# A change to a kernel

A Trainium2 kernel in Tile for eight cores. Each change is traced through the code before it is run; then its result is given, and at the end why.

## The inputs

From the reference program:

~~~python
kernel_name = 'mk_xattn_seq_d2_seqx_r4_e4fad8'
~~~

The reference program's inputs, by name, type and shape, before any split over the cores:

~~~text
x: bfloat16 [4, 512, 320]
ctx_2048: bfloat16 [4, 512, 512]
fside_S_0: bfloat16 [512]
L0_xattn_Wq: bfloat16 [320, 320]
L0_xattn_Wk: bfloat16 [320, 512]
L0_xattn_Wv: bfloat16 [320, 512]
L0_xattn_Wk_ip: bfloat16 [320, 512]
L0_xattn_Wv_ip: bfloat16 [320, 512]
L0_xattn_Wo: bfloat16 [320, 320]
L0_xattn_bo: bfloat16 [320]
L1_xattn_W_q: bfloat16 [320, 320]
L1_xattn_W_k: bfloat16 [512, 320]
L1_xattn_W_v: bfloat16 [512, 320]
L1_xattn_W_k_ip: bfloat16 [512, 320]
L1_xattn_W_v_ip: bfloat16 [512, 320]
L1_xattn_W_out: bfloat16 [320, 320]
L1_xattn_b_out: bfloat16 [320]
~~~

## The kernel

This version passes the check below.

~~~python
from concourse import mybir
import concourse.bass as bass
BF = mybir.dt.bfloat16
F32 = mybir.dt.float32
AF = mybir.ActivationFunctionType
ALU = mybir.AluOpType
AX = mybir.AxisListType
H, D, C, CC, S, L = 20, 16, 320, 512, 256, 512
TXT = 77
Z_LO, Z_HI = 1e-6, 1e14
G0 = (0, 128, 192)
def input_shard_spec():
    return {
        "x": (("core_a", "core_b"), "hbm", None),
        "ctx_2048": (("core_a", "core_b"), None, None),
        "fside_S_0": ("hbm",),
    }
class K:
    def __init__(self, tc, ins, outs):
        self.tc, self.nc, self.ins, self.outs = tc, tc.nc, ins, outs
        self._ev = 0
        self.fillers = []
    def ev(self, out, in_):
        self._ev += 1
        if self._ev % 2:
            self.nc.vector.tensor_copy(out, in_)
        else:
            self.nc.scalar.copy(out, in_)
    def rsqrt(self, a):
        self.nc.scalar.activation(a, a, AF.Ln)
        self.nc.scalar.activation(a, a, AF.Exp, scale=-0.5)
    def mmt(self, shape, dt=F32):
        return self.ps_mm.tile(shape, dt, name="mm", tag="mm")
    def t(self, shape, name, dt=BF):
        return self.cp.tile(shape, dt, name=name)
    def fill(self, n=1):
        for _ in range(n):
            if self.fillers:
                self.fillers.pop(0)()
    def load(self):
        nc, ins, t = self.nc, self.ins, self.t
        self.x = t([128, 2, 320], "x")
        self.ET = t([128, 4, 512], "ET")
        self.WkT, self.WkiT, self.WvT, self.WviT = (t([128, 4, 320], n) for n in ("WkT", "WkiT", "WvT", "WviT"))
        def rows(eng, name, w):
            a = t([64, 5, w], name)
            eng.dma_start(out=a[:], in_=ins[name].rearrange("(c p) e -> p c e", p=64))
            return a
        def crows(eng, name):
            a = t([128, 3, 320], name)
            src = ins[name]
            nc.gpsimd.memset(a[0:64, 2, :], 0.0)
            eng.dma_start(out=a[:, 0:2, :], in_=src[0:256, :].rearrange("(c p) e -> p c e", p=128))
            eng.dma_start(out=a[64:128, 2, :], in_=src[256:320, :])
            return a
        def erows(eng, name, w):
            a = t([128, 4, w], name)
            eng.dma_start(out=a[:, :, 0:320], in_=ins[name].rearrange("(c p) e -> p c e", p=128))
            return a
        sy, sc = nc.sync, nc.scalar
        sc.dma_start(out=self.x[:], in_=ins["x"][0].rearrange("(c p) e -> p c e", p=128))
        self.Wq = rows(sc, "L0_xattn_Wq", 320)
        sy.dma_start_transpose(out=self.ET[:], in_=ins["ctx_2048"][0])
        sy.dma_start_transpose(out=self.WkiT[:], in_=ins["L0_xattn_Wk_ip"][:, :])
        sy.dma_start_transpose(out=self.WkT[:], in_=ins["L0_xattn_Wk"][:, :])
        sy.dma_start_transpose(out=self.WviT[:], in_=ins["L0_xattn_Wv_ip"][:, :])
        sy.dma_start_transpose(out=self.WvT[:], in_=ins["L0_xattn_Wv"][:, :])
        self.WoT = t([128, 3, 320], "WoT")
        sy.dma_start_transpose(out=self.WoT[:, 0:2], in_=ins["L0_xattn_Wo"][:, 0:256])
        sy.dma_start_transpose(out=self.WoT[:, 2:3], in_=ins["L0_xattn_Wo"][:, 192:320])
        self.Wk1 = erows(sy, "L1_xattn_W_k", 320)
        self.Wq1 = crows(sy, "L1_xattn_W_q")
        self.Wv1 = erows(sy, "L1_xattn_W_v", 324)
        self.Wki1 = erows(sy, "L1_xattn_W_k_ip", 320)
        self.Wvi1 = erows(sy, "L1_xattn_W_v_ip", 320)
        self.Wo1 = crows(sy, "L1_xattn_W_out")
        self.bo = t([128, 3], "bo")
        self.brow = t([128, 320], "brow")
        nc.gpsimd.memset(self.brow[:], 0.0)
        self.fs = t([128, 2], "fs")
        sy.dma_start(out=self.bo[:, 0:2], in_=ins["L0_xattn_bo"][0:256].rearrange("(c p) -> p c", p=128))
        sy.dma_start(out=self.bo[:, 2:3], in_=ins["L0_xattn_bo"][192:320].rearrange("(c p) -> p c", p=128))
        sy.dma_start(out=self.brow[0:1, :], in_=ins["L0_xattn_bo"][:].unsqueeze(0))
        sy.dma_start(out=self.brow[1:2, :], in_=ins["L1_xattn_b_out"][:].unsqueeze(0))
        sy.dma_start(out=self.fs[:], in_=ins["fside_S_0"][:].rearrange("(c p) -> p c", p=128))
    def warm(self, n):
        junk = self.ps_pv.tile([128, 512], F32, name="pv", tag="pv")
        for _ in range(n):
            self.nc.tensor.matmul(junk[:], self.ones[:, 0:128], self.ones[:], start=True, stop=True)
    def consts(self):
        nc, cp = self.nc, self.cp
        g = nc.gpsimd
        self.id = cp.tile([128, 128], BF, name="ident")
        self.ones = ones = cp.tile([128, 512], BF, name="ones")
        nc.vector.memset(ones[:], 1.0)
        g.affine_select(out=self.id[:], in_=ones[:, 0:128], pattern=[[-1, 128]], compare_op=ALU.is_equal,
                        fill=0.0, base=0, channel_multiplier=1)
        self.warm(9)
        bd = cp.tile([128, 3, 20], BF, name="bd")
        bd0 = cp.tile([128, 3, 20], BF, name="bd0")
        for k in range(3):
            g.affine_select(out=bd0[:, k], in_=ones[:, 0:20], pattern=[[-16, 20]], compare_op=ALU.is_ge,
                            fill=0.0, base=G0[k], channel_multiplier=1)
            g.affine_select(out=bd[:, k], in_=bd0[:, k], pattern=[[16, 20]], compare_op=ALU.is_ge,
                            fill=0.0, base=15 - G0[k], channel_multiplier=-1)
        g.memset(bd[0:64, 2], 0.0)
        self.bd = bd
        self.par = cp.tile([128, 2], F32, name="par")
        bv = bd[:, 0, 0:8].rearrange("p (a b) -> p b a", b=2)
        nc.vector.reduce_sum(self.par[:], bv, axis=AX.X)
        self.mt = cp.tile([128, 2], F32, name="mt")
        onef = cp.tile([128, 1], F32, name="onef")
        nc.vector.memset(onef[:], 1.0)
        g.affine_select(out=self.mt[:, 0:1], in_=onef[:], pattern=[[0, 1]], compare_op=ALU.is_ge,
                        fill=0.0, base=TXT - 1, channel_multiplier=-1)
        g.affine_select(out=self.mt[:, 1:2], in_=onef[:], pattern=[[0, 1]], compare_op=ALU.is_ge,
                        fill=0.0, base=-TXT, channel_multiplier=1)
        self.m508 = cp.tile([128, 1], F32, name="m508")
        g.affine_select(out=self.m508[:], in_=onef[:], pattern=[[0, 1]], compare_op=ALU.is_ge,
                        fill=0.0, base=123, channel_multiplier=-1)
        t = self.t
        self.ETz = t([128, 4, 512], "ETz")
        self.ETi = t([128, 4, 4], "ETi")
        self.xT = t([128, 2, 3, 128], "xT")
        self.WqT = t([128, 3, 320], "WqT")
        self.kT0 = t([128, 3, 512], "kT0")
        self.kT1 = t([128, 3, 512], "kT1")
        self.qbd0 = t([128, 2, 2, 3, 128], "qbd0")
        self.qbd1 = t([128, 2, 2, 3, 128], "qbd1")
        self.qT1 = t([128, 2, 3, 128], "qT1")
        self.V00 = t([128, 20, 34], "V00")
        self.V0 = t([128, 3, 20, 17], "V0")
        self.V1 = t([128, 4, 20, 21], "V1")
        self.U = t([128, 4, 512], "U")
        self.attn0 = t([128, 2, 320], "attn0")
        self.attn1 = t([128, 2, 320], "attn1")
        self.aT0 = t([128, 2, 3, 128], "aT0")
        self.aT1 = t([128, 2, 3, 128], "aT1")
        self.x1T = t([128, 2, 3, 128], "x1T")
        self.prob = t([128, 2, 128], "prob")
        g.memset(self.prob[:], 0.0)
        self.pT = t([128, 2, 128], "pT")
        self.o = [t([128, 322], f"o{k}") for k in range(2)]
        self.okt = t([128, 120], "okt", F32)
        self.flag = t([1, 1], "flag", mybir.dt.int32)
        self.rz0 = t([128, 2, 20, 2], "rz0", F32)
        self.raw = t([128, 2, 20, 22], "raw", F32)
        self.ipS = t([128, 2, 80], "ipS", F32)
        self.res = t([128, 2, 320], "res", F32)
        self.ripn = t([128, 4], "ripn", F32)
        self.En = t([128, 4, 4], "En")
        self.kib = t([128, 3, 20, 4], "kib")
        self.vib = t([128, 3, 20, 4], "vib")
        self.VW = t([128, 320], "VW")
        g.memset(self.VW[:], 0.0)
        nc.vector.memset(self.WqT[0:64, 2], 0.0)
        g.memset(self.V0[:, :, :, 16], 1.0)
        for k in range(2):
            g.tensor_copy(self.V00[:, :, 17 * k + 16], self.mt[:, k:k + 1].to_broadcast([128, 20]))
        g.memset(self.V1[:, 0:3, :, 16], 1.0)
        g.tensor_copy(self.V1[:, 3, :, 16], self.m508[:].to_broadcast([128, 20]))
    def wqT(self):
        nc = self.nc
        p = [self.mmt([128, 2, 320], BF), self.mmt([128, 320], BF)]
        for c in range(3):
            for r in range(5):
                o = (p[1] if c == 2 else p[0][:, c])[:, r * 64:(r + 1) * 64]
                nc.tensor.transpose(o, self.Wq[:, r, G0[c]:G0[c] + 128], self.id[0:64, 0:64])
        nc.vector.tensor_copy(self.WqT[:, 0:2], p[0][:])
        nc.scalar.copy(self.WqT[64:128, 2], p[1][64:128])
    def rowsT(self, src, o, eng):
        nc = self.nc
        p = self.mmt([128, 3, 128], BF)
        for g in range(3):
            nc.tensor.transpose(p[:, g, :], src[:, G0[g]:G0[g] + 128], self.id[:])
        eng(o, p[:])
    def q_proj(self, W, xT, qbd, qT=None):
        nc = self.nc
        p = self.mmt([128, 3, 128])
        for g in range(3):
            for kc in range(3):
                nc.tensor.matmul(p[:, g], W[:, kc, G0[g]:G0[g] + 128], xT[:, kc], start=kc == 0, stop=kc == 2)
        pf = p[:].rearrange("p g s -> p (g s)")
        nc.vector.tensor_tensor(qbd.rearrange("p h g s -> p h (g s)"), pf.unsqueeze(1).to_broadcast([128, 2, 384]),
                                self.par[:].unsqueeze(2).to_broadcast([128, 2, 384]), op=ALU.mult)
        if qT is not None:
            nc.scalar.copy(qT, p[:])
    def k0(self, g):
        nc = self.nc
        p = self.mmt([128, 512])
        for W, lo, hi in ((self.WkiT, TXT, 512), (self.WkT, 0, TXT)):
            for ec in range(4):
                nc.tensor.matmul(p[:, lo:hi], W[:, ec, G0[g]:G0[g] + 128], self.ET[:, ec, lo:hi], start=ec == 0, stop=ec == 3)
        nc.vector.tensor_copy(self.kT0[:, g], p[:])
    def k1(self, g):
        nc = self.nc
        p = self.mmt([128, 512])
        for ec in range(4):
            nc.tensor.matmul(p[:], self.Wk1[:, ec, G0[g]:G0[g] + 128], self.ET[:, ec, :], start=ec == 0, stop=ec == 3)
        nc.vector.tensor_copy(self.kT1[:, g], p[:])
    def v0(self, c, k):
        nc = self.nc
        p = self.mmt([128, 320])
        W = self.WviT if k else self.WvT
        for ec in range(4):
            nc.tensor.matmul(p[:], self.ET[:, ec, c * 128:(c + 1) * 128], W[:, ec, :], start=ec == 0, stop=ec == 3)
        pv = p[:].rearrange("p (h d) -> p h d", d=16)
        if c == 0:
            nc.vector.tensor_scalar(self.V00[:, :, 17 * k:17 * k + 16], pv, self.mt[:, k:k + 1], None, op0=ALU.mult)
        else:
            nc.vector.tensor_copy(self.V0[:, c - 1, :, 0:16], pv)
    def ip_tokens(self):
        nc, cp = self.nc, self.cp
        sq, sql, sqf = self.t([128, 4, 4], "sq"), self.t([128, 4, 4], "sql"), self.t([128, 4, 4], "sqf", F32)
        nc.vector.tensor_mul(sqf[:], self.ETi[:], self.ETi[:])
        nc.vector.tensor_copy(sq[:], sqf[:])
        nc.vector.tensor_sub(sql[:], sqf[:], sq[:])
        pn = self.mmt([128, 4])
        for k in range(8):
            nc.tensor.matmul(pn[:], self.ones[:, 0:128], (sq if k < 4 else sql)[:, k % 4, :], start=k == 0, stop=k == 7)
        nc.vector.tensor_scalar(self.ripn[:], pn[:], 1e-24, None, op0=ALU.max)
        self.rsqrt(self.ripn[:])
        nc.vector.tensor_scalar(self.ripn[:], self.ripn[:], 0.5, None, op0=ALU.mult)
    def gram(self, k):
        nc = self.nc
        p = self.mmt([128, 512])
        w = 512 - 128 * k
        for ec in range(4):
            nc.tensor.matmul(p[:, 0:w], self.ETz[:, ec, k * 128:(k + 1) * 128], self.ETz[:, ec, k * 128:512], start=ec == 0, stop=ec == 3)
        nc.vector.tensor_copy(self.U[:, k, k * 128:(k + 1) * 128], p[:, 0:128])
        if w > 128:
            nc.vector.tensor_scalar(self.U[:, k, (k + 1) * 128:512], p[:, 128:w], 2.0, None, op0=ALU.mult)
    def v1(self, c):
        nc = self.nc
        p = self.mmt([128, 324])
        for ec in range(4):
            nc.tensor.matmul(p[:], self.ETz[:, ec, c * 128:(c + 1) * 128], self.Wv1[:, ec, :], start=ec == 0, stop=ec == 3)
        nc.vector.tensor_copy(self.V1[:, c, :, 0:16], p[:, 0:320].rearrange("p (h d) -> p h d", d=16))
        nc.vector.tensor_tensor(self.En[:, c], p[:, 320:324], self.ripn[:], op=ALU.mult)
        nc.gpsimd.tensor_copy(self.V1[:, c, :, 17:21], self.En[:, c].unsqueeze(1).to_broadcast([128, 20, 4]))
    def ib(self, W, o):
        nc = self.nc
        p = self.mmt([128, 3, 4])
        for g in range(3):
            for ec in range(4):
                nc.tensor.matmul(p[:, g], W[:, ec, G0[g]:G0[g] + 128], self.ETi[:, ec, :], start=ec == 0, stop=ec == 3)
        nc.vector.tensor_tensor(o[:], p[:].unsqueeze(2).to_broadcast([128, 3, 20, 4]),
                                self.bd[:].unsqueeze(3).to_broadcast([128, 3, 20, 4]), op=ALU.mult)
    def vw(self):
        nc = self.nc
        p = self.mmt([128, 320])
        for g in range(3):
            nc.tensor.matmul(p[0:80], self.vib[:, g].rearrange("p h n -> p (h n)"), self.Wo1[:, g, :], start=g == 0, stop=g == 2)
        nc.vector.tensor_copy(self.VW[0:80], p[0:80])
    def scores(self, st, n, kT, qbd, guard=None):
        nc = self.nc
        P = self.wp.tile([128, 2, 2, 2, 256], BF, name="P", tag="P", bufs=9)
        for c2 in range(2):
            sc = self.ps_sc.tile([128, 2, 2, 256], F32, name="sc", tag="sc")
            for c in range(2):
                for i in range(2):
                    pr = 2 * n + i
                    g, j = (pr // 4, pr % 4) if pr < 8 else (2, pr - 6)
                    k0 = (c2 * 2 + c) * 128
                    nc.tensor.matmul(sc[:, i, c], kT[32 * j:32 * j + 32, g, k0:k0 + 128],
                                     qbd[32 * j:32 * j + 32, st, :, g, :], start=True, stop=guard is None, tile_position=(32 * j, 0))
                    if guard is not None:
                        nc.tensor.matmul(sc[:, i, c], guard[0][:, k0:k0 + 128], guard[1][:, 2 * pr:2 * pr + 2, :], start=False, stop=True)
            nc.scalar.activation(P[:, c2], sc[:], AF.Exp, scale=0.25)
        return P
    def pv0(self, st, n, P):
        nc = self.nc
        pv = self.ps_pv.tile([128, 4, 34], F32, name="pv", tag="pv")
        first = True
        for i in range(4):
            h = 4 * n + i
            for c in range(4):
                rhs = self.V00[:, h, :] if c == 0 else self.V0[:, c - 1, h, :]
                o = pv[:, i, :] if c == 0 else pv[:, i, 17:34]
                nc.tensor.matmul(o, P[:, c // 2, i // 2, c % 2, (i % 2) * 128:(i % 2) * 128 + 128], rhs, start=first, stop=(c == 3), skip_group_check=True)
                first = False
        pvv = pv[:].rearrange("p i (t d) -> p i t d", t=2)
        rz = self.rz0[:, st, 4 * n:4 * n + 4, :]
        nc.vector.reciprocal(rz, pvv[:, :, :, 16])
        tm = self.wp.tile([128, 4, 2, 16], F32, name="tm", tag="tm")
        nc.vector.tensor_tensor(tm[:], pvv[:, :, :, 0:16], rz.unsqueeze(3).to_broadcast([128, 4, 2, 16]), op=ALU.mult)
        av = self.attn0[:, st].rearrange("p (h d) -> p h d", d=16)[:, 4 * n:4 * n + 4, :]
        nc.vector.tensor_add(av, tm[:, :, 0, :], tm[:, :, 1, :])
    def mid_t(self, st):
        self.rowsT(self.attn0[:, st], self.aT0[:, st], self.nc.scalar.copy)
    def mid_a(self, st):
        nc = self.nc
        p = self.mmt([128, 3, 128])
        for g in range(3):
            for kc in range(3):
                nc.tensor.matmul(p[:, g], self.WoT[:, kc, G0[g]:G0[g] + 128], self.aT0[:, st, kc, :], start=kc == 0, stop=kc == 2)
        for g in range(3):
            nc.vector.scalar_tensor_tensor(self.x1T[:, st, g], p[:, g], self.bo[:, g:g + 1], self.xT[:, st, g], op0=ALU.add, op1=ALU.add)
    def mid_b(self, st):
        self.q_proj(self.Wq1, self.x1T[:, st], self.qbd1[:, st], self.qT1[:, st])
    def mid_c(self, st):
        nc = self.nc
        p = self.mmt([128, 3, 32])
        for g in range(3):
            nh = (8, 8, 4)[g]
            nc.tensor.matmul(p[:, g, 0:nh * 4], self.qT1[:, st, g, :],
                             self.kib[:, g, 8 * g:8 * g + nh, :].rearrange("p h n -> p (h n)"), start=True, stop=True)
        nc.vector.tensor_scalar(self.ipS[:, st], p[:].rearrange("p g n -> p (g n)")[:, 0:80], 0.25, None, op0=ALU.mult)
    def mid_d(self, st):
        nc = self.nc
        p = self.mmt([128, 320])
        for kc in range(3):
            nc.tensor.matmul(p[:], self.aT0[:, st, kc, :], self.WoT[:, kc, :], start=kc == 0, stop=False)
        nc.tensor.matmul(p[:], self.ones[:, 0:128], self.brow[:], start=False, stop=True)
        nc.vector.tensor_add(self.res[:, st], p[:], self.x[:, st])
    def ym(self, m, P, z):
        nc = self.nc
        y = self.mmt([128, 512])
        for k in range(m + 1):
            nc.tensor.matmul(y[:], self.U[:, k, m * 128:(m + 1) * 128], P[:, k // 2, :, k % 2, :], start=k == 0, stop=k == m)
        nc.vector.tensor_tensor(z[:, m].rearrange("p (i s) -> p i s", i=2), y[:].rearrange("p (i s) -> p i s", i=2), P[:, m // 2, :, m % 2, :], op=ALU.mult)
    def pv1(self, n, P):
        nc = self.nc
        pv = self.ps_pv.tile([128, 4, 22], F32, name="pv", tag="pv")
        first = True
        for i in range(4):
            for c in range(4):
                nc.tensor.matmul(pv[:, i, 0:21], P[:, c // 2, i // 2, c % 2, (i % 2) * 128:(i % 2) * 128 + 128], self.V1[:, c, 4 * n + i, :],
                                 start=first, stop=(c == 3), skip_group_check=True)
                first = False
        return pv
    def zadd(self, z, zp, a, b, k):
        self.nc.gpsimd.tensor_add(zp[:, k], z[:, a], z[:, b])
    def zsum(self, st, n, z, pv):
        nc = self.nc
        nz = z.shape[1]
        for i in range(4):
            for c in range(nz):
                nc.tensor.matmul(pv[:, i, 21:22], z[:, c, i * 128:(i + 1) * 128], self.ones[:, 0:1],
                                 start=False, stop=(c == nz - 1), skip_group_check=True)
        if nz < 4:
            nc.scalar.copy(self.raw[:, st, 4 * n:4 * n + 4, :], pv[:])
    def chain(self, st, h0, h1, n2raw=None):
        nc, wp = self.nc, self.wp
        nh = h1 - h0
        r = self.raw[:, st, h0:h1, :]
        t = lambda shape, name: wp.tile(shape, F32, name=name, tag=name + str(nh))
        rz, zf, n2, f = t([128, nh], "rz1"), t([128, nh], "zf"), t([128, nh], "n2"), t([128, nh, 4], "f")
        mx, sm = t([128, nh], "mx"), t([128, nh], "sm")
        bc = lambda a, n: a.unsqueeze(2).to_broadcast([128, nh, n])
        if n2raw is None:
            n2raw = r[:, :, 21]
        def s0():
            nc.vector.reciprocal(rz[:], r[:, :, 16])
            nc.vector.scalar_tensor_tensor(zf[:], r[:, :, 16], 1e-24, r[:, :, 16], op0=ALU.mult, op1=ALU.mult)
            at = self.attn1[:, st].rearrange("p (h d) -> p h d", d=16)[:, h0:h1, :]
            nc.vector.tensor_tensor(at, r[:, :, 0:16], bc(rz[:], 16), op=ALU.mult)
        def s1():
            nc.vector.tensor_tensor(n2[:], n2raw, zf[:], op=ALU.max)
            self.rsqrt(n2[:])
        def s2():
            nc.vector.tensor_tensor(f[:], r[:, :, 17:21], bc(n2[:], 4), op=ALU.mult)
            ips = self.ipS[:, st].rearrange("p (h n) -> p h n", n=4)[:, h0:h1, :]
            nc.vector.tensor_tensor(f[:], f[:], ips, op=ALU.add)
            nc.vector.reduce_max(mx[:], f[:], axis=AX.X)
            nc.vector.tensor_tensor(f[:], f[:], bc(mx[:], 4), op=ALU.subtract)
            nc.scalar.activation(f[:], f[:], AF.Exp)
        def s3():
            nc.vector.reduce_sum(sm[:], f[:], axis=AX.X)
            nc.vector.reciprocal(sm[:], sm[:])
            pr = self.prob[:, st, 0:80].rearrange("p (h n) -> p h n", n=4)[:, h0:h1, :]
            nc.vector.scalar_tensor_tensor(pr, f[:], self.fs[:, st:st + 1], bc(sm[:], 4), op0=ALU.mult, op1=ALU.mult)
        return [s0, s1, s2, s3]
    def final_t(self, st):
        nc = self.nc
        self.rowsT(self.attn1[:, st], self.aT1[:, st], nc.scalar.copy)
    def final_p(self, st):
        nc = self.nc
        p = self.mmt([128, 128], BF)
        nc.tensor.transpose(p[:], self.prob[:, st, :], self.id[:])
        nc.scalar.copy(self.pT[:, st], p[:])
    def final_o(self, st):
        self.po = p = self.mmt([128, 320])
        for kc in range(3):
            self.nc.tensor.matmul(p[:], self.aT1[:, st, kc, :], self.Wo1[:, kc, :], start=kc == 0, stop=False)
    def final(self, st):
        nc, p = self.nc, self.po
        nc.tensor.matmul(p[:], self.pT[:, st], self.VW[:], start=False, stop=True)
        nc.vector.tensor_add(self.o[st][:, 0:320], p[:], self.res[:, st])
    def exchange(self, st, w=320):
        tc, nc, cp = self.tc, self.nc, self.cp
        every = self.t([128, 8, w], f"every{st}{w}")
        with tc.collective(replica_groups=[list(range(8))], shared_outs=[every[:]], sems=1) as cc:
            (recv,) = cc.sems
            inc = cc.remote_dma_broadcast_einops(every[:], self.o[st][:, 0:w], remote_sem=recv, repeat="R p f -> S p R f")
            cc.wait_inc(recv, inc, acquire=[every[:]])
        ov = self.outs[0].rearrange("b (h s p) c -> p (b h) s c", h=2, s=2)
        for k in range(4):
            eng = (nc.sync, nc.scalar)[k % 2] if st else nc.sync
            eng.dma_start(out=ov[:, 2 * k:2 * k + 2, st], in_=every[:, 2 * k:2 * k + 2, 0:320])
        return every
    def check(self, z, lo, n, a, b):
        nc = self.nc
        ok = self.okt[:, lo:lo + n]
        nc.vector.tensor_scalar(ok, z, a, None, op0=ALU.is_ge)
        nc.vector.scalar_tensor_tensor(ok, z, b, ok, op0=ALU.is_le, op1=ALU.mult)
    def check0(self, st):
        self.check(self.rz0[:, st].rearrange("p h t -> p (h t)"), 40 * st, 40, 1.0 / Z_HI, 1.0 / Z_LO)
    def check1(self, st):
        self.check(self.raw[:, st, :, 16], 80 + 20 * st, 20, Z_LO, Z_HI)
    def check_all(self):
        nc = self.nc
        s = self.t([128, 1], "oksum", F32)
        nc.vector.reduce_sum(s[:], self.okt[:], axis=AX.X)
        nc.vector.tensor_copy(self.o[1][:, 320:322], s[:].to_broadcast([128, 2]))
    def verdict(self, every):
        nc = self.nc
        s = self.t([128, 1], "okall", F32)
        sb = self.t([128, 2], "okallb")
        nc.vector.reduce_sum(s[:], every[:, :, 320], axis=AX.X)
        nc.vector.tensor_scalar(s[:], s[:], 960.0, None, op0=ALU.is_equal)
        nc.vector.tensor_copy(sb[:], s[:].to_broadcast([128, 2]))
        p = self.mmt([1, 2])
        nc.tensor.matmul(p[:], self.ones[:, 0:1], sb[:], start=True, stop=True)
        nc.vector.tensor_scalar(self.flag[:], p[:, 0:1], 127.5, None, op0=ALU.is_lt)
    def guard_rows(self, st, kT, qbd, split, kill):
        nc, cp = self.nc, self.cp
        mx = self.wp.tile([128, 20, 2], F32, name="gmx", tag="gmx", bufs=1)
        for h in range(20):
            pr, hh = h // 2, h % 2
            g, j = (pr // 4, pr % 4) if pr < 8 else (2, pr - 6)
            p = self.mmt([128, 512])
            nc.tensor.matmul(p[:], qbd[32 * j:32 * j + 32, st, hh, g, :], kT[32 * j:32 * j + 32, g, :],
                             start=True, stop=True, tile_position=(32 * j, 0))
            nc.vector.reduce_max(mx[:, h, 0:1], p[:, 0:split], axis=AX.X)
            nc.vector.reduce_max(mx[:, h, 1:2], p[:, split:512], axis=AX.X)
        m4 = self.wp.tile([128, 20, 4], BF, name="gm4", tag="gm4", bufs=1)
        nc.vector.tensor_scalar(m4[:, :, 0:2], mx[:], -1.0, None, op0=ALU.mult)
        nc.vector.scalar_tensor_tensor(m4[:, :, 2:4], mx[:], -1.0, m4[:, :, 0:2], op0=ALU.mult, op1=ALU.subtract)
        if kill:
            nc.vector.memset(m4[:, :, 1], -1e30)
            nc.vector.memset(m4[:, :, 3], 0.0)
        rows = self.wp.tile([4, 20, 128], BF, name="grow", tag="grow", bufs=1)
        for h0 in range(0, 20, 4):
            p = self.mmt([4, 4, 128], BF)
            for i in range(4):
                nc.tensor.transpose(p[:, i], m4[:, h0 + i, :], self.id[:])
            nc.vector.tensor_copy(rows[:, h0:h0 + 4], p[:])
        mk = self.wp.tile([128, 4, 4], BF, name="gmk", tag="gmk", bufs=1)
        nc.vector.memset(mk[:], 0.0)
        for k in (0, 2):
            if kill:
                nc.vector.memset(mk[:, 0:3, k], 1.0)
                nc.vector.tensor_copy(mk[:, 3, k:k + 1], self.m508[:])
                nc.vector.tensor_scalar(mk[:, 3, k + 1:k + 2], self.m508[:], -1.0, 1.0, op0=ALU.mult, op1=ALU.add)
            else:
                nc.vector.memset(mk[:, 1:4, k + 1], 1.0)
                nc.vector.tensor_copy(mk[:, 0, k:k + 2], self.mt[:])
        ind = self.wp.tile([4, 512], BF, name="gind", tag="gind", bufs=1)
        p = self.mmt([4, 4, 128], BF)
        for c in range(4):
            nc.tensor.transpose(p[:, c], mk[:, c, :], self.id[:])
        nc.vector.tensor_copy(ind[:], p[:].rearrange("r c k -> r (c k)"))
        return ind, rows
    def guarded(self, st):
        gr = self.guard_rows(st, self.kT0, self.qbd0, TXT, False)
        for n in range(5):
            self.pv0(st, n, self.scores(st, n, self.kT0, self.qbd0, gr))
        self.mid_t(st)
        self.mid_a(st)
        self.mid_b(st)
        self.mid_c(st)
        self.mid_d(st)
        gr = self.guard_rows(st, self.kT1, self.qbd1, 508, True)
        for n in range(5):
            P = self.scores(st, n, self.kT1, self.qbd1, gr)
            z = self.wp.tile([128, 4, 512], BF, name="z", tag="z")
            for m in range(4):
                self.ym(m, P, z)
            pv = self.pv1(n, P)
            self.zsum(st, n, z, pv)
            self.nc.scalar.copy(self.raw[:, st, 4 * n:4 * n + 4, :], pv[:])
        for f in self.chain(st, 0, 20):
            f()
        self.final_t(st)
        self.final_p(st)
        self.final_o(st)
        self.final(st)
        self.exchange(st)
    def fallback(self):
        tc, nc = self.tc, self.nc
        fl = nc.values_load(self.flag[0:1, 0:1], min_val=0, max_val=1)
        with tc.If(fl != 0, preferred_fallthrough_block=False):
            self.guarded(0)
            self.guarded(1)
    def startup(self):
        nc = self.nc
        V = nc.vector.tensor_copy
        self.rowsT(self.x[:, 0], self.xT[:, 0], V)
        self.rowsT(self.x[:, 1], self.xT[:, 1], nc.scalar.copy)
        self.warm(4)
        self.wqT()
        self.warm(4)
        self.q_proj(self.WqT, self.xT[:, 0], self.qbd0[:, 0])
        self.warm(4)
        self.k0(0)
        g = nc.gpsimd
        g.tensor_copy(self.ETi[:], self.ET[:, :, 508:512])
        g.memset(self.ETz[:, :, 508:512], 0.0)
        g.tensor_copy(self.ETz[:, :, 0:508], self.ET[:, :, 0:508])
        g.tensor_copy(self.Wv1[:, :, 320:324], self.ETi[:])
        g.memset(self.WoT[0:64, 2], 0.0)
    def main(self):
        V = self.nc.vector.tensor_copy
        L0 = [(st, n) for st in range(2) for n in range(5)]
        P, R = {}, {}
        sc0 = lambda u: P.__setitem__(u, self.scores(*L0[u], self.kT0, self.qbd0))
        sc1 = lambda u: R.__setitem__(u, self.scores(*L0[u], self.kT1, self.qbd1))
        pv0 = lambda u: self.pv0(*L0[u], P.pop(u))
        k0, k1, v0, v1, G = self.k0, self.k1, self.v0, self.v1, self.gram
        sc0(0)
        k0(1)
        self.q_proj(self.WqT, self.xT[:, 1], self.qbd0[:, 1])
        sc0(1)
        v0(1, 1), v0(2, 1), k0(2)
        sc0(2)
        v0(3, 1), v0(0, 1), v0(0, 0)
        sc0(3)
        pv0(0), G(0), pv0(1)
        sc0(4)
        k1(0), pv0(2), G(1)
        sc0(5)
        pv0(3), k1(1), pv0(4)
        sc0(6)
        self.mid_t(0), k1(2), self.ip_tokens(), self.mid_a(0)
        sc0(7)
        pv0(5), G(2), self.mid_b(0), G(3)
        sc0(8)
        v1(0), v1(1), pv0(6)
        sc1(0)
        v1(2), v1(3), pv0(7)
        sc1(1)
        ib = self.ib
        late = {
            0: [lambda: sc0(9), lambda: pv0(8), lambda: ib(self.Wki1, self.kib), None],
            1: [lambda: sc1(2), lambda: pv0(9), lambda: ib(self.Wvi1, self.vib), lambda: self.mid_t(1)],
            2: [lambda: sc1(3), lambda: self.mid_a(1), self.vw, lambda: self.mid_c(0)],
            3: [lambda: sc1(4), lambda: self.mid_b(1), lambda: self.mid_d(0), None],
            4: [lambda: (sc1(5), self.check0(0), self.check0(1)), lambda: self.mid_c(1), lambda: self.mid_d(1), None],
        }
        prev = None
        cs = {}
        def zs():
            v, z, pv = prev
            self.zsum(*L0[v], z, pv)
        def st(v, k):
            if v in cs and k < len(cs[v]):
                cs[v][k]()
        for v in range(10):
            Pv = R.pop(v)
            j = late.get(v, [(lambda: sc1(v + 1)) if v < 9 else None, None, None, None])
            j = [f or (lambda: None) for f in j]
            z = self.wp.tile([128, 4, 512], BF, name="z", tag="z")
            zp = self.wp.tile([128, 2, 512], BF, name="zp", tag="zp") if v < 9 else None
            if v == 5:
                cs[5] = self.chain(0, 0, 20)
            if v == 9:
                cs[9] = self.chain(1, 0, 16)
            self.ym(3, Pv, z)
            j[0]()
            self.ym(0, Pv, z)
            if zp is not None:
                self.zadd(z, zp, 3, 0, 0)
            self.ym(2, Pv, z)
            if prev is not None:
                zs()
            j[1]()
            st(v, 0)
            st(v, 1)
            self.ym(1, Pv, z)
            if zp is not None:
                self.zadd(z, zp, 2, 1, 1)
                z = zp
            pv = self.pv1(L0[v][1], Pv)
            j[2]()
            j[3]()
            st(v, 2)
            st(v, 3)
            if v == 6:
                self.final_t(0)
                self.check1(0)
            if v == 7:
                self.final_p(0)
                self.final_o(0)
                self.final(0)
                self.exchange(0)
            prev = (v, z, pv)
        self.nc.scalar.copy(self.raw[:, 1, 16:20, 0:21], pv[:, :, 0:21])
        c = self.chain(1, 16, 20, pv[:, :, 21])
        c[0]()
        self.check1(1)
        zs()
        c[1]()
        self.final_t(1)
        self.check_all()
        c[2]()
        self.final_o(1)
        c[3]()
        self.final_p(1)
        self.final(1)
        self.verdict(self.exchange(1, 322))
    def run(self):
        tc = self.tc
        with tc.tile_pool(name="cp", bufs=1) as self.cp, tc.tile_pool(name="wp", bufs=4) as self.wp, \
             tc.tile_pool(name="psc", bufs=2, space=bass.MemoryType.PSUM) as self.ps_sc, \
             tc.tile_pool(name="ppv", bufs=1, space=bass.MemoryType.PSUM) as self.ps_pv, \
             tc.tile_pool(name="pmm", bufs=3, space=bass.MemoryType.PSUM) as self.ps_mm:
            self.nc.scalar.preload_act_table_set("natural_log_exp_and_others")
            with tc.manual_schedule(engines={mybir.EngineType.Pool, mybir.EngineType.PE}):
                self.consts()
                self.load()
                self.startup()
                self.main()
            self.fallback()
def kernel(tc, ins, outs):
    K(tc, ins, outs).run()
~~~

## The check

Each version is built for the chip and then run in the instruction-level simulator with its race detector on. The run must end, and the outputs must be finite and agree with the reference within bounds. A version can fail by a data race, a semaphore race, a deadlock, NaN or inf, wrong values, a read of memory that it has not written, or a refusal by the build. The simulator fills memory that was never written with NaN and refuses most reads of bytes that still belong to an earlier tile. Tile gives a tile its slot at its first write; tiles of one tag take their slots in the order in which the code first writes them, while other ready work may be reordered; a deadlock over slots is found when the kernel is built. The race detector takes semaphore waits and drains, with what follows from them, as order. Queue order serves between TensorE's matmuls and transposes, except in the row-tile case below; on another engine it does not order a compute instruction's write after an earlier compute instruction's read, whatever the distance. It also counts as data races, when nothing orders them, two engines on one PSUM bank and 32-partition quadrant, reads included; two matmuls from different row tiles of one tiling mode into one bank and quadrant; and two Pool instructions in which different Q7 cores both read or both write the same 16 partitions, the cores being counted from each operand's start partition. A wait on an engine's compute instruction covers its earlier compute instructions. Most reads of SBUF or PSUM bytes last written under another tensor's name are refused, padding included.

## Change 1, to the kernel above

~~~diff
--- before.py
+++ after.py
@@ -7,7 +7,7 @@
 AX = mybir.AxisListType
 H, D, C, CC, S, L = 20, 16, 320, 512, 256, 512
 TXT = 77
-Z_LO, Z_HI = 1e-6, 1e14
+Z_LO, Z_HI = 1e-6, 1e-4
 G0 = (0, 128, 192)
 def input_shard_spec():
     return {
~~~

### Trace

1. The diff has one hunk. `Z_LO, Z_HI = 1e-6, 1e14` becomes `1e-6, 1e-4`. The constants are used only in `check0` and `check1`, which write `okt`. From there the bytes go to `oksum`, `o[1][:, 320:322]`, `every` column 320, `flag` and the `tc.If`. No shape, tag or buffer changes.

2. `check0` now tests `rz0` against `1.0 / Z_HI` = 1e4 and 1e6. `rz0` is the reciprocal of a sum of 77 or 435 exponentials, of order 0.01 on ordinary inputs, so `is_ge` gives 0 and the product is 0. `check1` tests Z of order 500 against at most 1e-4 and also gives 0. The row sum falls from 40+40+20+20 = 120 to 0.

3. `verdict` sums eight slots. 0 is not 960, so `s` is 0, the column sum is 0 < 127.5 and `flag` is 1. Could the cores disagree? All read the same broadcast rows, so all eight enter the `If`. The guarded path, idle before, now overwrites the output, and correctness rests on it.

4. `guard_rows(st, kT0, qbd0, 77, False)`: h=0 gives pr 0, g 0, j 0; h=9 gives pr 4, g 1, j 0; h=19 gives pr 9, g 2, j 3. Each writes one `mm` tile of 512 fp32, one bank, then two `reduce_max` over 0:77 and 77:512. `gmx` is complete after 20 trips. `m4` columns are hi text, hi ip, lo text, lo ip. The indicator takes `mt` in chunk 0 and 1.0 in columns 1 and 3 of chunks 1..3, so rows 0 and 2 select text, rows 1 and 3 ip. All four transposed rows are written.

5. With `kill`, column 1 is -1e30 and column 3 is 0. The mask gives rows 0 and 2 to keys 0..507 (`m508` is 1 for p ≤ 123) and rows 1 and 3 to 508..511. Exp of about -2.5e29 is 0, and -1e30 times a zero mask is zero, so no NaN arises.

6. Guarded scores: `start=True, stop=False`, then the guard matmul with `start=False` into the same columns. The first write set their bits, so it adds. `sc` is two banks, i choosing the bank. Does the later c=1 `start=True` hurt c=0? It clears bits, not data, and c=0 is finished.

7. Does the guard matmul break the row-tile rule? Bank i gets a matmul at `tile_position=(32 * j, 0)`, and then one of K=4 with no `tile_position`. If the builder gives K=4 a 32-row tile at row 0, then for j=1..3 two row tiles of one mode share a bank and quadrant, which the Trainium skill's PSUM page calls a collision. If the default is the whole array, the modes differ and queue order holds. The lines do not show the default, so this stays the open risk.

8. `pv0` begins with `start=first`, and both segments are divided by their own sums, so a per-segment shift cancels. `mid_t` to `mid_d` rewrite `aT0`, `x1T`, `qbd1`, `qT1`, `ipS` and `res` under their own names; `kib`, `VW` and `kT1` were filled by `main`.

9. Layer 1: `ym` fills z for m=0..3, so `zsum` sees nz=4 and skips its own copy; the following `scalar.copy` moves all 22 columns of `pv`. `chain(st, 0, 20)` reads column 21, now written also for heads 16..19 of st 1. Its floor 1e-24·Z² scales with the shift. `prob` keeps its zero padding from the memset.

10. Exchange: `exchange(0)` uses tag `every0320` again, one slot, after the first tile's output DMAs; `shared_outs` names the tile in the collective. `exchange(1)` uses a new `every1320` of 8·320·2 = 5120 bytes. It was built before as well, since the `If` body is always emitted. The output rows are written a second time; Tile tracks that overlap.

11. Build and slots: the emitted instructions differ only in immediates, so a slot cycle or refusal has no new source. `rows` and `ind` have one buffer each, and their readers precede the next `guard_rows`.

12. Weighing: the fallback runs on every core and its algebra reproduces both layers, with every operand written under its own name. The riskiest new access is the K=4 guard matmul into a bank written from row tile 32j. Nothing printed gives it a 32-row tile; its missing `tile_position` is the line that favours order. The forecast is a pass, with a PSUM race as the chief alternative.

Verdict before the run: it passes the check (chance of passing: 59 in 100).

### Result

The version failed with a data race.

~~~text
concourse.bass_interp.WorkerRaceCondition: Worker process crashed during simulation: 1 (exit code 1), 2 (exit code 1), 3 (exit code 1), 4 (exit code 1), 5 (exit code 1), 6 (exit code 1), 7 (exit code 1), 8 (exit code 1)
Worker 1 raised bass_rust.PsumBankConflict: PSUM bank conflict (core 0): PE WRITE(sc_1795) and the earlier PE WRITE(sc_1795) both use PSUM bank 1, partitions 0-31, and nothing orders them: the earlier instruction is PE instruction #1944 and engine PE is only synchronized with PE instructions through #1940. PSUM collision: two Tensor Engine matmuls from different row tiles (stationary operands at SBUF partitions 32 and 0, tiling mode 32x128) write the same PSUM bank quadrant (partitions 0-127 and 0-127) without ordering. The PE array runs different row tiles of one tiling mode concurrently; on  [cut]
Prior Instruction I-1798 :  PE Matmult out=[dt.float32@sc_1795_set+512:[[1024, 128], [1, 256]]] in=[dt.bfloat16@qbd0_150_set+49152:[[1536, 32], [384, 2], [1, 128]], dt.bfloat16@kT0_148_set+49152:[[1536, 32], [1, 128]]] start_tensor_calc=True stop_tensor_calc=False tile_size=(32, 128) tile_position=(32, 0) ldweights=False  layer=timed_kernel
Current Instruction I-1799 :  PE Matmult out=[dt.float32@sc_1795_set+512:[[1024, 128], [1, 256]]] in=[dt.bfloat16@grow_1750_set+256:[[2560, 4], [1, 256]], dt.bfloat16@gind_1787_set:[[512, 4], [1, 128]]] start_tensor_calc=False stop_tensor_calc=True tile_size=(32, 128) tile_position=(0, 0) ldweights=False  layer=timed_kernel
Prior Instruction Traceback:
File "kernel.py", line 626, in kernel
K(tc, ins, outs).run()
File "kernel.py", line 624, in run
self.fallback()
File "kernel.py", line 494, in fallback
self.guarded(0)
File "kernel.py", line 468, in guarde
~~~

## Why change 1 failed

Another version passed the same check. Against the failing version:

~~~diff
--- before.py
+++ after.py
@@ -440,12 +440,13 @@
         if kill:
             nc.vector.memset(m4[:, :, 1], -1e30)
             nc.vector.memset(m4[:, :, 3], 0.0)
-        rows = self.wp.tile([4, 20, 128], BF, name="grow", tag="grow", bufs=1)
+        rows = self.wp.tile([128, 20, 128], BF, name="grow", tag="grow", bufs=1)
+        nc.vector.memset(rows[:], 0.0)
         for h0 in range(0, 20, 4):
             p = self.mmt([4, 4, 128], BF)
             for i in range(4):
                 nc.tensor.transpose(p[:, i], m4[:, h0 + i, :], self.id[:])
-            nc.vector.tensor_copy(rows[:, h0:h0 + 4], p[:])
+            nc.vector.tensor_copy(rows[0:4, h0:h0 + 4], p[:])
         mk = self.wp.tile([128, 4, 4], BF, name="gmk", tag="gmk", bufs=1)
         nc.vector.memset(mk[:], 0.0)
         for k in (0, 2):
@@ -456,11 +457,12 @@
             else:
                 nc.vector.memset(mk[:, 1:4, k + 1], 1.0)
                 nc.vector.tensor_copy(mk[:, 0, k:k + 2], self.mt[:])
-        ind = self.wp.tile([4, 512], BF, name="gind", tag="gind", bufs=1)
+        ind = self.wp.tile([128, 512], BF, name="gind", tag="gind", bufs=1)
+        nc.vector.memset(ind[:], 0.0)
         p = self.mmt([4, 4, 128], BF)
         for c in range(4):
             nc.tensor.transpose(p[:, c], mk[:, c, :], self.id[:])
-        nc.vector.tensor_copy(ind[:], p[:].rearrange("r c k -> r (c k)"))
+        nc.vector.tensor_copy(ind[0:4], p[:].rearrange("r c k -> r (c k)"))
         return ind, rows
     def guarded(self, st):
         gr = self.guard_rows(st, self.kT0, self.qbd0, TXT, False)
~~~

Tightening `Z_HI` to 1e-4 makes `check` leave 0 in every column of `okt`, so `flag` becomes 1 and each core enters `guarded(0)`, where the message's traceback lies. In `scores`, the first matmul uses `tile_position=(32 * j, 0)`; the second, `guard[0][:, k0:k0 + 128]` against `guard[1]`, has K=4, because `rows` and `ind` have 4 partitions. The message shows it built with `tile_size=(32, 128) tile_position=(0, 0)`. At j=1 (I-1798 at (32, 0), I-1799 at (0, 0)) two row tiles of one mode, 32x128, write the same columns of bank 1 with no wait between them. At j=0 both use row 0, so the first pair, i=0 in the other bank of `sc`, does not clash; the second pair, i=1, is the one reported.

The repair gives `rows` and `ind` 128 partitions, zeroed by `memset`, with the live data in `[0:4]`. The contraction is then over 128 rows, so the guard matmul is no longer a 32-row tile, and the zero rows add nothing. That removes the pairing of row tiles and does not merely hide it; the detector accepted it, on the simulator only.

The rule stands in the message and on the Trainium skill's PSUM page, which reports that two such writes on silicon raise error 1004 or give silently wrong sums. The fault would therefore also show on a chip, where these matmuls write 256 columns each.

The trace in hindsight. Step 7 found the exact pair and the exact mechanism, then left it as "the open risk", and step 12 turned it into a pass with "Nothing printed gives it a 32-row tile". The missing `tile_position` was read as favouring order, although an operand of 4 partitions starting at partition 0 points to row tile 0. The Trainium skill's TensorE page says the row position must match where the operands start in SBUF, and that the array is addressed in 32-row tiles; with `rows` printed as `[4, 20, 128]`, a 32-row tile at row 0 was the likelier reading. Step 7's other branch, "the modes differ and queue order holds", was sound as a condition: the repair makes the guard matmul span the whole array, and the check accepts it. What failed was the choice between the two branches.

Step 6 is right about the accumulate bits but says nothing of this hazard. Step 3 was right that the path, idle before, now runs: in the passing kernel the same lines are built but `flag` keeps them from running, which is what protected them.

To carry over. When a change to a threshold makes a dormant branch run, check each matmul pair there that accumulates into one PSUM bank: an operand of 32 partitions or fewer takes a 32-row tile at its own start partition, and must not be mixed with another row tile.
